# A change to a kernel

A Trainium2 kernel in Tile. Each change is traced through the code before it is run; then its result is given, and at the end why.

## The inputs

The reference program's inputs, by name, type and shape:

~~~text
x: float32 [128, 64, 128]
cond_1024: float32 [128, 128]
ctx_1024: float32 [128, 64, 128]
L0_xcond_adaln_w: float32 [128, 768]
L0_xcond_adaln_b: float32 [768]
L0_xcond_qkv_w: float32 [128, 384]
L0_xcond_qkv_b: float32 [384]
L0_xcond_sa_proj_w: float32 [128, 128]
L0_xcond_sa_proj_b: float32 [128]
L0_xcond_q_w: float32 [128, 128]
L0_xcond_q_b: float32 [128]
L0_xcond_kv_w: float32 [128, 256]
L0_xcond_kv_b: float32 [256]
L0_xcond_ca_proj_w: float32 [128, 128]
L0_xcond_ca_proj_b: float32 [128]
L0_xcond_fc1_w: float32 [128, 512]
L0_xcond_fc1_b: float32 [512]
L0_xcond_fc2_w: float32 [512, 128]
L0_xcond_fc2_b: float32 [128]
L1_xcond_Wq: float32 [128, 128]
L1_xcond_bq: float32 [128]
L1_xcond_Wkv: float32 [128, 256]
L1_xcond_bkv: float32 [256]
L1_xcond_Wp: float32 [128, 128]
L1_xcond_bp: float32 [128]
L1_xcond_Wss_q: float32 [128, 256]
L1_xcond_bss_q: float32 [256]
L1_xcond_Wss_kv: float32 [128, 256]
L1_xcond_bss_kv: float32 [256]
L2_xcond_W_mod: float32 [128, 768]
L2_xcond_b_mod: float32 [768]
L2_xcond_W_qkv: float32 [128, 384]
L2_xcond_b_qkv: float32 [384]
L2_xcond_W_proj: float32 [128, 128]
L2_xcond_b_proj: float32 [128]
L2_xcond_W_qc: float32 [128, 128]
L2_xcond_b_qc: float32 [128]
L2_xcond_W_kvc: float32 [128, 256]
L2_xcond_b_kvc: float32 [256]
L2_xcond_W_cproj: float32 [128, 128]
L2_xcond_b_cproj: float32 [128]
L2_xcond_W_mlp1: float32 [128, 512]
L2_xcond_b_mlp1: float32 [512]
L2_xcond_W_mlp2: float32 [512, 128]
L2_xcond_b_mlp2: float32 [128]
L3_xcond_ln_gamma: float32 [128]
L3_xcond_ln_beta: float32 [128]
L3_xcond_Wq: float32 [128, 128]
L3_xcond_Wk: float32 [128, 128]
L3_xcond_Wv: float32 [128, 128]
L3_xcond_router_W: float32 [384, 3]
L3_xcond_router_b: float32 [3]
L3_xcond_e_w1: float32 [3, 384, 256]
L3_xcond_e_b1: float32 [3, 256]
L3_xcond_e_w2: float32 [3, 256, 128]
L3_xcond_e_b2: float32 [3, 128]
L3_xcond_gate_w1: float32 [384, 128]
L3_xcond_gate_b1: float32 [128]
L3_xcond_gate_w2: float32 [128, 128]
L3_xcond_gate_b2: float32 [128]
L3_xcond_out_w: float32 [128, 128]
L3_xcond_out_b: float32 [128]
~~~

## The kernel

This version passes the check below. Parts that the changes do not touch are left out, as marked.

~~~python
from contextlib import ExitStack
import concourse.bass as bass
import concourse.tile as tile
from concourse import mybir
from concourse.bass import ts
from concourse.masks import make_identity
from concourse._compat import with_exitstack
F32 = mybir.dt.float32
AF = mybir.ActivationFunctionType
ALU = mybir.AluOpType
AX = mybir.AxisListType
PSUM = bass.MemoryType.PSUM
P = 128
NST = 16
TT = 4
NB = 8
L = 64
NT = TT * P
# ... lines 19 to 29 left out
_ROW = {}
for _name, _n in _VECS:
    _ROW[_name] = sum(n for _, n in _VECS[: len(_ROW)])
# ... lines 33 to 45 left out
_RAW = [
    "x", "cond_1024", "ctx_1024", *_WTS,
    "L0_xcond_ca_proj_b", "L1_xcond_bp", "L2_xcond_b_cproj", "L3_xcond_router_b", "L3_xcond_e_b2",
]
@with_exitstack
def tile_kernel(ctx: ExitStack, tc: tile.TileContext, a: dict, out: bass.AP):
    nc = tc.nc
    V, S, G, T = nc.vector, nc.scalar, nc.gpsimd, nc.tensor
    cp = ctx.enter_context(tc.tile_pool(name="cp", bufs=1))
    def const(shape, name):
        return cp.tile(shape, F32, tag=name, name=name)
# ... lines 57 to 59 left out
    cond = const([P, P], "cond")
    nc.sync.dma_start(cond, a["cond_1024"])
    vec_rows = const([_NVEC, P], "vec_rows")
    nc.scalar.dma_start(vec_rows, a["vecs"])
    mask = const([P, 4], "mask")
    nc.scalar.dma_start(mask, a["mask"])
    w = {}
    def load_weights(prefix, pool=cp):
        for name, (k, n) in _WTS.items():
            if name.startswith(prefix):
                t = pool.tile([P, k, n], F32, tag=name, name=name)
                src = a[name]
                if len(src.shape) == 3:
                    src = src.rearrange("e c n -> (e c) n")
                nc.sync.dma_start(t, src.rearrange("(k p) n -> p k n", p=P))
                w[name] = t
    xs = [const([P, TT, P], f"x{s}") for s in range(NST)]
    def load_groups(which):
        for s in which:
            nc.sync.dma_start(xs[s], x_d[s])
    load_weights("L0_xcond_adaln")
    load_groups((0, 1))
    load_weights(("L0_xcond_qkv", "L0_xcond_sa"))
    load_groups((2, 3))
    load_weights(("L0_xcond_q_", "L0_xcond_kv", "L0_xcond_ca", "L0_xcond_f"))
    load_groups(range(4, NST))
    load_weights("L1")
    load_weights("L2")
    load_weights(("L3_xcond_W", "L3_xcond_r", "L3_xcond_g", "L3_xcond_o"))
    row_bias = {}
    for name, n in (("L0_xcond_ca_proj_b", P), ("L1_xcond_bp", P), ("L2_xcond_b_cproj", P), ("L3_xcond_router_b", 3)):
        t = const([P, n], name)
        nc.scalar.dma_start(t, a[name].rearrange("(o n) -> o n", o=1).broadcast_to([P, n]))
        row_bias[name] = t
    e_b2 = const([3, P], "e_b2")
    nc.scalar.dma_start(e_b2, a["L3_xcond_e_b2"])
    ident = const([P, P], "ident")
# ... lines 97 to 112 stand in the diff
    scT = const([P, P], "scT")
    mods = {}
    def col(name, i=0):
# ... lines 116 to 181 stand in the diff
        return t.rearrange("p (b l) -> p b l", b=NB)
    ctx_rs = {eps: const([P, NST, TT], f"ctx_rs{i}") for i, eps in enumerate((1e-5, 1e-6))}
    ctx_nb = {eps: const([P, NST, TT], f"ctx_nb{i}") for i, eps in enumerate((1e-5, 1e-6))}
    def stats(pool, src, mv):
        st = pool.tile([P, TT, 6], F32, tag="st", name="st")
        for t in range(TT):
            V.bn_stats(st[:, t, :], src[:, t, :])
# ... lines 189 to 193 left out
    def power(rs, mv, eps):
        G.tensor_scalar(rs, mv[:, :, 1], eps, 1.0, ALU.add, ALU.mult)
        G.tensor_tensor(rs, rs, nhalf, ALU.pow)
        return rs
    def stats_of(pool, src, eps):
        mv = pool.tile([P, TT, 2], F32, tag="mv", name="mv")
        stats(pool, src, mv)
        return mv, inv_std(pool, mv, eps)
    def transposed(psum, src):
        ps = psum.tile([P, 512], F32, tag="mm", name="psT")
        for t in range(TT):
            T.transpose(ps[:, ts(t, P)], src[:, t, :], ident)
        return ps
    def modulated(pool, ps, name, scale, shift, s, tag="xm"):
        xm = pool.tile([P, NT], F32, tag=tag, name=tag)
        V.tensor_tensor(by_batch(xm), by_batch(ps), mod(name, scale, s), ALU.mult)
        G.tensor_tensor(by_batch(xm), by_batch(xm), mod(name, shift, s), ALU.add)
        return xm
    def modulated_by_act(pool, ps, name, scale, shift, s, tag="xm"):
        xm = pool.tile([P, NT], F32, tag=tag, name=tag)
        for b in range(NB):
            k = NB * s + b
            S.activation(
                xm[:, ts(b, L)], ps[:, ts(b, L)], AF.Identity,
                bias=mods[name][:, shift, k : k + 1], scale=mods[name][:, scale, k : k + 1],
            )
        return xm
    def normed_by_pool(pool, src, mv, rs, tag):
        nmu = pool.tile([P, TT], F32, tag="nmu" + tag, name="nmu")
        G.tensor_scalar(nmu, mv[:, :, 0], -1.0, 0.0, ALU.mult, ALU.add)
        xn = pool.tile([P, TT, P], F32, tag=tag, name=tag)
        for t in range(TT):
            G.tensor_scalar(
                xn[:, t, :], src[:, t, :], nmu[:, t : t + 1], rs[:, t : t + 1], ALU.add, ALU.mult
            )
        return xn
    def copied(pool, ps, tag):
        t = pool.tile([P, NT], F32, tag=tag, name=tag)
        S.copy(t, ps)
        return t
    turn = [0]
    def prepare(pools, at):
        pool, psum = pools[:2]
        s, layer = at["s"], at["layer"]
        eps = 1e-5 if layer == "L1c" else 1e-6
        cross = layer[2] == "c"
        if cross:
            c = pool.tile([P, TT, P], F32, tag="c", name="c", bufs=3)
            nc.sync.dma_start(c, ctx_d[s])
        yield
        mv, rs = stats_of(pool, xs[s], eps)
        yield
        xn = normed_by_pool(pool, xs[s], mv, rs, "xn")
# ... lines 247 to 253 stand in the diff
                        bias=ctx_nb[eps][:, s, t : t + 1], scale=ctx_rs[eps][:, s, t : t + 1],
                    )
        yield
        if layer == "L1c":
            kv_in = modulated_by_act(pool, transposed(psum, cn), "L1_xcond_Wss_kv", 0, 1, s, "cm")
        elif cross:
            kv_in = copied(pool, transposed(psum, cn), "cm")
        else:
            q_in = kv_in = modulated_by_act(pool, transposed(psum, xn), at["wmod"], 1, 0, s)
# ... lines 263 to 265 left out
        elif layer == "L1c":
            q_in = modulated(pool, transposed(psum, xn), "L1_xcond_Wss_q", 0, 1, s)
        else:
            q_in = copied(pool, transposed(psum, xn), "xm")
        yield
        pk = psum.tile([P, 512], F32, tag="mm", name="pk")
        T.matmul(pk, at["wk"], kv_in, start=True, stop=True)
        kT = pool.tile([P, NT], F32, tag="kT", name="kT")
        S.activation(kT, pk, AF.Identity, bias=at["bk"])
        i = turn[0] % 2
        turn[0] += 1
        vbd = vbds[i]
        kbd = pool.tile([P, 4, NB, L], F32, tag="kbd", name="kbd")
        for j in range(4):
            G.tensor_scalar(
                kbd[:, j], by_batch(kT), mask[:, j : j + 1], 1.0, ALU.mult, ALU.mult
            )
        yield
        pq = psum.tile([P, 512], F32, tag="mm", name="pq")
        T.matmul(pq, at["wq"], q_in, start=True, stop=True)
        qT = pool.tile([P, NT], F32, tag="qT", name="qT")
# ... lines 287 to 289 left out
        pvv = psum.tile([P, NB, L], F32, tag="mm", name="pvv")
        for b in range(NB):
            for j in range(2):
                T.matmul(
                    pvv[ts(j, L), b, :], kv_in[:, ts(b, L)], wv_pair[:, j],
# ... lines 295 to 297 left out
        S.copy(vbd[0:L, :, :, 0:HD], pv4[0:L])
        S.copy(vbd[L:P, :, :, HD : 2 * HD], pv4[L:P])
        at.update(qT=qT, kbd=kbd, vbd=vbd)
    def scores(pools, at, u):
        pool, _, psc, _ = pools
        qT, kbd = at["qT"], at["kbd"]
        sc = psc.tile([P, 4, 512], F32, tag="sc", name="sc")
# ... lines 305 to 317 left out
        V.tensor_tensor(
            e, sc.rearrange("p g (m k) -> p (g m) k", k=L),
            mx.unsqueeze(2).broadcast_to([P, 32, L]), ALU.subtract,
        )
        return e
    def turned(pools, e, eT, gg):
        pp = pools[3].tile([P, 2, 512], F32, tag="pt", name="pp")
        e6 = e.rearrange("p (g t i j) k -> p g t i (j k)", g=4, t=2, i=2)
        for g2 in range(2):
            for i in range(2):
                for t2 in range(2):
                    for h in range(2):
                        T.transpose(
                            pp[:, h, ts(4 * g2 + 2 * i + t2, L)],
                            e6[ts(h, L), 2 * gg + g2, t2, i], ident[ts(h, L), ts(h, L)],
                        )
        S.activation(eT[:, gg], pp, AF.Exp, scale=HD ** -0.5)
    def weighted(pools, at, u, eT):
        pool, psum = pools[:2]
        po = psum.tile([P, 2, 256], F32, tag="mm", name="po")
        e7 = eT.rearrange("p a h (g i t q) -> p a h g i t q", g=2, i=2, t=2)
        for i in range(2):
            for t2 in range(2):
                for h in range(2):
                    for g in range(4):
                        T.matmul(
                            po[ts(g, 32), i, ts(2 * t2 + h, L)],
                            at["vbd"][:, 4 * u + 2 * t2 + h, 2 * g + i, :],
# ... lines 346 to 348 left out
        if u == 0:
            at["o"] = pool.tile([P, 2, NT], F32, tag="o", name="o")
        S.copy(at["o"][:, :, ts(u, 256)], po)
    def finish(pools, at):
        pool, psum = pools[:2]
        s, o = at["s"], at["o"]
        cross = at["layer"][2] == "c"
        sums = dp.tile([16, NT], F32, tag="sums", name="sums", bufs=2)
        for g in range(4):
            nc.sync.dma_start(
                sums[ts(g, 4), :].rearrange("(i j) t -> j i t", i=2),
                o[32 * g + 16 : 32 * g + 18, :, :],
            )
        rc = pool.tile([P, L], F32, tag="rc", name="rc")
        nc.sync.dma_start(rc, sums.rearrange("h (c t) -> (h c) t", t=L))
        for g in range(4):
            nc.sync.dma_start(o[32 * g + 16 : 32 * g + 32, 0, :], o[32 * g : 32 * g + 16, 1, :])
        yield
# ... lines 367 to 373 stand in the diff
            for i in range(2):
                t = pool.tile([P, TT, P], F32, tag=f"gt{i}", name="gt")
                for h in range(2):
                    r = gates[at["wp"]][i].rearrange("(s t h) c -> s h t c", t=TT, h=2)[s, h]
# ... lines 378 to 384 stand in the diff
        yield
        py = psum.tile([P, TT, P], F32, tag="mm", name="py")
        for t in range(TT):
            T.matmul(py[:, t, :], oT[:, ts(t, P)], w[at["wp"]][:, 0], start=True, stop=True)
        if cross:
            V.tensor_add(xs[s], xs[s], py)
        else:
            y = pool.tile([P, TT, P], F32, tag="y", name="y")
            V.tensor_tensor(y, py, gt[0], ALU.mult)
            G.tensor_tensor(xs[s], xs[s], y, ALU.add)
    def attend(pools, ats):
        n = len(ats)
        prep = [prepare(pools, at) for at in ats]
        fin = [finish(pools, at) for at in ats]
# ... lines 399 to 409 stand in the diff
            )
            if u == 0:
                go(prep, i + 4)
            if now:
                now["e"] = scores(pools, now["at"], now["u"])
            if last:
                last["eT"] = pools[0].tile([P, 2, 2, 512], F32, tag="eT", name="eT")
                turned(pools, last["e"], last["eT"], 0)
            if past:
                weighted(pools, past["at"], past["u"], past["eT"])
            if u == 0:
                go(fin, i - 3)
                go(prep, i + 1)
            else:
                go(prep, i + 1)
            if last:
                turned(pools, last["e"], last["eT"], 1)
            if u == 0:
                go(prep, i + 2)
                go(fin, i - 2)
                go(prep, i + 3)
            else:
                go(prep, i + 1)
                go(prep, i + 2)
# ... lines 434 to 439 stand in the diff
                "L0s": ("L0_xcond_adaln_w", "L0_xcond_qkv_w", "L0_xcond_qkv_b", "L0_xcond_sa_proj_w"),
                "L2s": ("L2_xcond_W_mod", "L2_xcond_W_qkv", "L2_xcond_b_qkv", "L2_xcond_W_proj"),
            }[layer]
            m = w[wqkv][:, 0]
            return dict(
                s=s, layer=layer, wmod=wmod, wp=wp, wq=m[:, 0:P], bq=col(bqkv, 0),
                wk=m[:, P : 2 * P], bk=col(bqkv, 1), wv=m[:, 2 * P : 3 * P],
            )
        wq, bq, wkv, bkv, wp = {
            "L0c": (
                "L0_xcond_q_w", "L0_xcond_q_b", "L0_xcond_kv_w", "L0_xcond_kv_b",
                "L0_xcond_ca_proj_w",
            ),
            "L1c": ("L1_xcond_Wq", "L1_xcond_bq", "L1_xcond_Wkv", "L1_xcond_bkv", "L1_xcond_Wp"),
            "L2c": (
                "L2_xcond_W_qc", "L2_xcond_b_qc", "L2_xcond_W_kvc", "L2_xcond_b_kvc",
                "L2_xcond_W_cproj",
            ),
        }[layer]
        m = w[wkv][:, 0]
        return dict(
# ... lines 461 to 475 stand in the diff
        stats(pool, c, mv)
        nmu = pool.tile([P, TT], F32, tag="nmuc", name="nmuc")
        G.tensor_scalar(nmu, mv[:, :, 0], -1.0, 0.0, ALU.mult, ALU.add)
# ... lines 479 to 499 stand in the diff
            V.scalar_tensor_tensor(
                by_batch(d["y"]), by_batch(d["py"]), col(b2), mod(wmod, 5, d["s"]),
                ALU.add, ALU.mult,
            )
        def leave(d):
            pt = psum.tile([P, 512], F32, tag="mm", name="psB")
            for t in range(TT):
                T.transpose(pt[:, ts(t, P)], d["y"][:, ts(t, P)], ident)
            V.tensor_add(xs[d["s"]], xs[d["s"]], pt.rearrange("p (t c) -> p t c", t=TT))
        ds = [dict(s=s) for s in range(NST)]
# ... lines 510 to 519 stand in the diff
            go(enter, j + 1)
            go(hidden, j, 1)
            go(output, j - 1, 1)
# ... lines 523 to 661 stand in the diff
        def sb(shape, tag, bufs=2):
            return pool.tile(shape, F32, tag=tag, name=tag, bufs=bufs)
        def load(d):
            s = d["s"]
            d["c"] = sb([P, TT, P], "c", 3)
            nc.sync.dma_start(d["c"], ctx_d[s])
            d["mv"], d["rs"] = stats_of(pool, xs[s], 1e-5)
        def norm(d):
            d["xn"] = normed_by_pool(pool, xs[d["s"]], d["mv"], d["rs"], "xn")
        def nx(d):
            ps = transposed(pmm, d["xn"])
            d["nx"] = sb([P, NT], "nx", 3)
            S.activation(
                d["nx"], ps, AF.Identity, bias=col("L3_xcond_ln_beta"),
                scale=col("L3_xcond_ln_gamma"),
            )
        def context(d):
            ps = transposed(pmm, d["c"])
            d["cT"] = sb([P, NT], "cT")
# ... lines 681 to 687 stand in the diff
            ps = mm("psc")[:, : TT * L].rearrange("p (t k) -> p t k", t=TT)
            for t in range(TT):
                for h in range(2):
                    r = ts(2 * t + h, L)
                    T.matmul(ps[ts(h, L), t, :], d["qT"][:, r], d["cT"][:, r], start=True, stop=True)
            mx = sb([P, TT], "mx")
            V.tensor_reduce(mx, ps, AX.X, ALU.max)
            e = d["e"] = sb([P, TT, L], "e")
            V.tensor_tensor(e, ps, mx.unsqueeze(2).broadcast_to([P, TT, L]), ALU.subtract)
        def weights(d):
            e = d["e"]
            S.activation(e, e, AF.Exp, scale=P ** -0.5)
# ... lines 700 to 706 stand in the diff
                    pd[r, :, r], e[r], sm[r].unsqueeze(2).broadcast_to([L, TT, L]), ALU.mult
                )
        def turn_weights(d):
            ps = transposed(pmm, d["pd"])
            d["pT"] = sb([P, NT], "pT")
            S.copy(d["pT"], ps)
        def evidence(d):
            ps = mm("pu")
            for t in range(TT):
                T.matmul(
                    ps[:, ts(t, P)], d["c"][:, t, :], d["pT"][:, ts(t, P)], start=True, stop=True
                )
            d["u"] = sb([P, NT], "u", 3)
            S.copy(d["u"], ps)
        def router(d):
            ps = mm("pr")
# ... lines 723 to 735 stand in the diff
            T.transpose(ps[:, 0:P], d["lgT"].rearrange("p h l -> p (h l)"), ident)
            lv = ps[:, 0:P].rearrange("p (t e) -> p t e", t=TT)[:, :, 0:3]
            lm = sb([P, TT], "lm")
            V.tensor_reduce(lm, lv, AX.X, ALU.max)
            d["lg"] = sb([P, TT, 3], "lg")
            V.tensor_tensor(d["lg"], lv, lm.unsqueeze(2).broadcast_to([P, TT, 3]), ALU.subtract)
        def shares(d):
            lg = d["lg"]
            S.activation(lg, lg, AF.Exp)
# ... lines 745 to 751 stand in the diff
        def turn_shares(d):
            ps = mm("pp")
            T.transpose(ps[:, 0:P], d["pr"].rearrange("p t e -> p (t e)"), ident)
            d["prT"] = sb([P, P], "prT")
            S.copy(d["prT"], ps[:, 0:P])
# ... lines 757 to 772 stand in the diff
        def gate(d):
            ps = mm("pg")
            for t in range(TT):
                T.matmul(
                    ps[:, ts(t, P)], d[6][:, ts(t, P)], w["L3_xcond_gate_w2"][:, 0],
                    start=True, stop=True,
                )
# ... lines 780 to 786 stand in the diff
            d["acc"] = sb([P, TT, P], "acc")
        def output(d, t):
            po = po_pool.tile([P, 4, P], F32, tag="po", name="po")
            for ex in range(3):
# ... lines 791 to 799 stand in the diff
                V.scalar_tensor_tensor(
                    acc, po[:, ex, :], d["pr"][:, t, ex : ex + 1], acc, ALU.mult, ALU.add
                )
            V.tensor_add(acc, po[:, 3, :], acc)
        def store(d):
            acc = d["acc"]
            G.tensor_tensor(acc, acc, d["g"], ALU.mult)
            G.tensor_tensor(acc, acc, xs[d["s"]], ALU.add)
            nc.sync.dma_start(out_d[d["s"]], acc)
        ds = [dict(s=s) for s in range(NST)]
        def go(f, j, *more):
            if 0 <= j < NST:
                f(ds[j], *more)
        go(load, 0)
        go(norm, 0)
        go(load, 1)
        for j in range(-2, NST):
            a_, b_, c_ = j, j + 1, j + 2
            go(norm, c_ + 1)
# ... lines 819 to 821 left out
            go(nx, c_)
# ... lines 823 to 843 left out
    with ExitStack() as stack:
        pool = stack.enter_context(tc.tile_pool(name="wk", bufs=2))
        pmm = stack.enter_context(tc.tile_pool(name="mm", bufs=3, space=PSUM))
        ph_pool = stack.enter_context(tc.tile_pool(name="ph", bufs=3, space=PSUM))
        po_pool = stack.enter_context(tc.tile_pool(name="po", bufs=2, space=PSUM))
        with tc.manual_schedule():
            layer_3(pool, pmm, ph_pool, po_pool)
def kernel(**inputs):
# ... lines 852 to 866 left out
    shape = given["x"].shape
# ... lines 868 to 872 left out
~~~

## The check

Each version is built for the chip and then run in the instruction-level simulator with its race detector on. The run must end, and the outputs must be finite and agree with the reference within bounds. A version can fail by a data race, a semaphore race, a deadlock, NaN or inf, wrong values, a read of memory that it has not written, or a refusal by the build. The simulator fills memory that was never written with NaN and refuses most reads of bytes that still belong to an earlier tile. Tile gives a tile its slot at its first write; tiles of one tag take their slots in the order in which the code first writes them, while other ready work may be reordered; a deadlock over slots is found when the kernel is built.

## Change 1, to the kernel above

~~~diff
--- before.py
+++ after.py
@@ -97,16 +97,22 @@
     make_identity(nc, ident)
     nhalf = const([P, TT], "nhalf")
     G.memset(nhalf, -0.5)
-    masked = ExitStack()
-    mp = masked.enter_context(tc.tile_pool(name="mp", bufs=1))
+    stack = ExitStack()
+    mp = stack.enter_context(tc.tile_pool(name="mp", bufs=1))
     dp = ctx.enter_context(tc.tile_pool(name="dp", bufs=1, space=bass.MemoryType.DRAM))
-    vbds = []
-    for i in range(2):
-        t = mp.tile([P, NB, 8, 32], F32, tag=f"vbd{i}", name=f"vbd{i}")
+    pools = (
+        stack.enter_context(tc.tile_pool(name="wk", bufs=2)),
+        stack.enter_context(tc.tile_pool(name="mm", bufs=2, space=PSUM)),
+        stack.enter_context(tc.tile_pool(name="sc", bufs=1, space=PSUM)),
+        stack.enter_context(tc.tile_pool(name="pt", bufs=1, space=PSUM)),
+    )
+    def mm(name):
+        return pools[1].tile([P, 512], F32, tag="mm", name=name)
+    vbds = [mp.tile([P, NB, 8, 32], F32, tag=f"vbd{i}", name=f"vbd{i}") for i in range(2)]
+    def clear(t):
         G.memset(t, 0.0)
         G.memset(t[0:L, :, :, 16:17], 1.0)
         G.memset(t[L:P, :, :, 17:18], 1.0)
-        vbds.append(t)
     vec = const([P, _NVEC], "vec")
     vec1 = const([P, _NVEC], "vec1")
     condT = const([P, P], "condT")
@@ -116,66 +122,65 @@
         r = _ROW[name] + i
         return vec[:, r : r + 1]
     proj_bias = {}
-    def modulations(ps0, *which):
-        for wname, bname, n, scales in which:
-            m = const([P, n, P], "mod_" + wname)
-            for i in range(n):
-                pm = ps0.tile([P, 512], F32, tag="ps", name="pm")
-                T.matmul(pm[:, :P], w[wname][:, 0, ts(i, P)], scT, start=True, stop=True)
+    def modulations(wname, bname, n, scales):
+        mods[wname] = const([P, n, P], "mod_" + wname)
+        def part(which):
+            pm = mm("pm")
+            for j, i in enumerate(which):
+                T.matmul(pm[:, ts(j, P)], w[wname][:, 0, ts(i, P)], scT, start=True, stop=True)
+            for j, i in enumerate(which):
                 r = _ROW[bname] + i
                 b = (vec1 if i in scales else vec)[:, r : r + 1]
-                V.tensor_scalar_add(m[:, i, :], pm[:, :P], b)
-            mods[wname] = m
-    def folded_column(ps0, wp, bp, bv, i):
-        pb = ps0.tile([P, 512], F32, tag="ps", name="pb")
+                V.tensor_scalar_add(mods[wname][:, i, :], pm[:, ts(j, P)], b)
+        return [lambda q=q: part(range(q, min(q + 2, n))) for q in range(0, n, 2)]
+    def folded_column(wp, bp, bv, i):
+        pb = mm("pb")
         T.matmul(pb[:, 0:1], w[wp][:, 0], col(bv, i), start=True, stop=True)
         t = const([P, 1], "pb_" + wp)
         V.tensor_add(t, pb[:, 0:1], col(bp))
         proj_bias[wp] = t
     gates = {}
-    def gate_table(ps0, wmod, wp):
+    def gate_table(wmod, wp):
         table = dp.tile([2, P, P], F32, tag="gate_" + wp, name="gate_" + wp)
         rows = const([P, 2, P], "gate_rows")
         gb = const([P, P], "gate_bias")
         V.tensor_scalar_mul(gb, mods[wmod][:, 2, :], proj_bias[wp])
+        pg = mm("pg")
         for i, src in enumerate((mods[wmod][:, 2, :], gb)):
-            pg = ps0.tile([P, 512], F32, tag="ps", name="pg")
-            T.transpose(pg[:, :P], src, ident)
-            V.tensor_copy(rows[:, i, :], pg[:, :P])
+            T.transpose(pg[:, ts(i, P)], src, ident)
+        V.tensor_copy(rows, pg[:, 0 : 2 * P].rearrange("p (i c) -> p i c", i=2))
         nc.sync.dma_start(table.rearrange("i b c -> b i c"), rows)
         gates[wp] = table
-    def folded_row(ps0, wp, bp, bv):
+    def folded_row(wp, bp, bv):
         bvs = const([P, P], "bvs")
         V.tensor_copy(bvs, col(bv, 1).broadcast_to([P, P]))
-        pb = ps0.tile([P, 512], F32, tag="ps", name="pb")
+        pb = mm("pb")
         T.matmul(pb[:, :P], bvs, w[wp][:, 0], start=True, stop=True)
         V.tensor_add(row_bias[bp], row_bias[bp], pb[:, :P])
         proj_bias[wp] = row_bias[bp]
-    with tc.tile_pool(name="ps0", bufs=2, space=PSUM) as ps0:
-        pc = ps0.tile([P, 512], F32, tag="ps", name="pc")
+    def condition():
+        pc = mm("pc")
         T.transpose(pc[:, :P], cond, ident)
         V.tensor_copy(condT, pc[:, :P])
         S.activation(scT, pc[:, :P], AF.Silu)
-        pv = ps0.tile([P, 512], F32, tag="ps", name="pv")
+        pv = mm("pv")
         T.transpose(pv[:, :_NVEC], vec_rows, ident[:_NVEC, :_NVEC])
         V.tensor_copy(vec, pv[:, :_NVEC])
         V.tensor_scalar_add(vec1, vec, 1.0)
-        modulations(ps0, ("L0_xcond_adaln_w", "L0_xcond_adaln_b", 6, (1, 4)))
-        folded_column(ps0, "L0_xcond_sa_proj_w", "L0_xcond_sa_proj_b", "L0_xcond_qkv_b", 2)
-        gate_table(ps0, "L0_xcond_adaln_w", "L0_xcond_sa_proj_w")
-        folded_row(ps0, "L0_xcond_ca_proj_w", "L0_xcond_ca_proj_b", "L0_xcond_kv_b")
-    def later_layers():
-        with tc.tile_pool(name="ps0", bufs=4, space=PSUM) as ps0:
-            modulations(
-                ps0,
-                ("L1_xcond_Wss_q", "L1_xcond_bss_q", 2, (0,)),
-                ("L1_xcond_Wss_kv", "L1_xcond_bss_kv", 2, (0,)),
-                ("L2_xcond_W_mod", "L2_xcond_b_mod", 6, (1, 4)),
-            )
-            folded_column(ps0, "L2_xcond_W_proj", "L2_xcond_b_proj", "L2_xcond_b_qkv", 2)
-            gate_table(ps0, "L2_xcond_W_mod", "L2_xcond_W_proj")
-            folded_row(ps0, "L1_xcond_Wp", "L1_xcond_bp", "L1_xcond_bkv")
-            folded_row(ps0, "L2_xcond_W_cproj", "L2_xcond_b_cproj", "L2_xcond_b_kvc")
+    first_mods = modulations("L0_xcond_adaln_w", "L0_xcond_adaln_b", 6, (1, 4))
+    def first_tables():
+        folded_column("L0_xcond_sa_proj_w", "L0_xcond_sa_proj_b", "L0_xcond_qkv_b", 2)
+        gate_table("L0_xcond_adaln_w", "L0_xcond_sa_proj_w")
+        folded_row("L0_xcond_ca_proj_w", "L0_xcond_ca_proj_b", "L0_xcond_kv_b")
+    later_tables = [
+        *modulations("L1_xcond_Wss_kv", "L1_xcond_bss_kv", 2, (0,)),
+        *modulations("L1_xcond_Wss_q", "L1_xcond_bss_q", 2, (0,)),
+        *modulations("L2_xcond_W_mod", "L2_xcond_b_mod", 6, (1, 4)),
+        lambda: folded_row("L1_xcond_Wp", "L1_xcond_bp", "L1_xcond_bkv"),
+        lambda: folded_column("L2_xcond_W_proj", "L2_xcond_b_proj", "L2_xcond_b_qkv", 2),
+        lambda: gate_table("L2_xcond_W_mod", "L2_xcond_W_proj"),
+        lambda: folded_row("L2_xcond_W_cproj", "L2_xcond_b_cproj", "L2_xcond_b_kvc"),
+    ]
     def mod(name, i, s):
         return mods[name][:, i, ts(s, NB)].unsqueeze(2).broadcast_to([P, NB, L])
     def by_batch(t):
@@ -247,7 +252,7 @@
         if cross:
             cn = c
             if layer != "L0c":
-                cn = pool.tile([P, TT, P], F32, tag="cn", name="cn")
+                cn = pool.tile([P, TT, P], F32, tag="cn", name="cn", bufs=1)
                 for t in range(TT):
                     S.activation(
                         cn[:, t, :], c[:, t, :], AF.Identity,
@@ -367,7 +372,7 @@
         V.reciprocal(rc, rc)
         recs = dp.tile([16, NT], F32, tag="recs", name="recs", bufs=2)
         nc.sync.dma_start(recs.rearrange("h (c t) -> (h c) t", t=L), rc)
-        rb = pool.tile([P, NT], F32, tag="rb", name="rb")
+        rb = pool.tile([P, NT], F32, tag="rb", name="rb", bufs=1)
         nc.sync.dma_start(rb, recs.unsqueeze(1).broadcast_to([16, HD, NT]))
         if not cross:
             gt = []
@@ -378,7 +383,7 @@
                     nc.sync.dma_start(t[ts(h, L)], r.unsqueeze(0).broadcast_to([L, TT, P]))
                 gt.append(t)
         yield
-        oT = pool.tile([P, NT], F32, tag="oT", name="oT")
+        oT = pool.tile([P, NT], F32, tag="oT", name="oT", bufs=1)
         G.tensor_tensor(oT, o[:, 0, :], rb, ALU.mult)
         bias = proj_bias[at["wp"]].unsqueeze(1).broadcast_to([P, TT, P]) if cross else gt[1]
         G.tensor_tensor(xs[s], xs[s], bias, ALU.add)
@@ -399,11 +404,16 @@
         def go(gens, i):
             if 0 <= i < n:
                 next(gens[i], None)
-        for i, parts in enumerate((8, 5, 3, 2)):
-            for _ in range(parts):
+        def ahead(*which):
+            for i in which:
                 go(prep, i)
+        heads = [
+            lambda: ahead(0, 1, 2, 0, 1, 0, 1),
+            lambda: ahead(0, 0, 0, 0, 0),
+            lambda: ahead(2, 1, 1, 2, 3, 3),
+        ]
         halves = [dict(at=at, u=u) for at in ats for u in range(2)]
-        for k in range(2 * n + 6):
+        def step(k):
             i, u = divmod(k, 2)
             now, last, past = (
                 halves[k - d] if 0 <= k - d < 2 * n else None for d in range(3)
@@ -434,6 +444,7 @@
                 go(fin, i - 1)
                 go(fin, i - 2)
                 go(prep, i + 4)
+        return heads, [lambda k=k: step(k) for k in range(2 * n + 5)]
     def attention_of(s, layer):
         if layer[2] == "s":
             wmod, wqkv, bqkv, wp = {
@@ -461,15 +472,8 @@
             s=s, layer=layer, wp=wp, wq=w[wq][:, 0], bq=col(bq), wk=m[:, 0:P], bk=col(bkv, 0),
             wv=m[:, P : 2 * P],
         )
-    def mlp(wmod, w1, b1, w2, b2, beside=None):
-        with ExitStack() as stack:
-            pool = stack.enter_context(tc.tile_pool(name="wk", bufs=2))
-            psum = stack.enter_context(tc.tile_pool(name="mm", bufs=3, space=PSUM))
-            ph_pool = stack.enter_context(tc.tile_pool(name="ph", bufs=3, space=PSUM))
-            py_pool = stack.enter_context(tc.tile_pool(name="py", bufs=2, space=PSUM))
-            with tc.manual_schedule():
-                mlp_loop(pool, psum, ph_pool, py_pool, wmod, w1, b1, w2, b2, beside)
-    def measure_context(pool, s):
+    def measure_context(s):
+        pool = pools[0]
         c = pool.tile([P, TT, P], F32, tag="c", name="c", bufs=3)
         nc.sync.dma_start(c, ctx_d[s])
         mv = pool.tile([P, TT, 2], F32, tag="mvc", name="mvc")
@@ -479,21 +483,26 @@
         for eps in ctx_rs:
             rs = power(ctx_rs[eps][:, s], mv, eps)
             G.tensor_tensor(ctx_nb[eps][:, s], nmu, rs, ALU.mult)
-    def mlp_loop(pool, psum, ph_pool, py_pool, wmod, w1, b1, w2, b2, beside):
+    def mlp(wmod, w1, b1, w2, b2, beside):
+        pool, psum, psc, ppt = pools
         def measure(d):
             d["mv"], d["rs"] = stats_of(pool, xs[d["s"]], 1e-6)
         def norm(d):
             d["xn"] = normed_by_pool(pool, xs[d["s"]], d["mv"], d["rs"], "xn")
         def enter(d):
             d["xm"] = modulated(pool, transposed(psum, d["xn"]), wmod, 4, 3, d["s"])
-            d["h"] = pool.tile([P, 4, NT], F32, tag="h", name="h")
+            d["h"] = pool.tile([P, 4, NT], F32, tag="e", name="h")
         def hidden(d, f):
-            ph = ph_pool.tile([P, 512], F32, tag="ph", name="ph")
+            if f == 0:
+                d["ph"] = psc.tile([P, 4, 512], F32, tag="sc", name="ph")
+            ph = d["ph"][:, f]
             T.matmul(ph, w[w1][:, 0, ts(f, P)], d["xm"], start=True, stop=True)
             S.activation(d["h"][:, f, :], ph, AF.Gelu_apprx_tanh, bias=col(b1, f))
         def output(d, f):
             if f == 0:
-                d["py"] = py_pool.tile([P, 512], F32, tag="py", name="py")
+                if not pys:
+                    pys.append(ppt.tile([P, 2, 512], F32, tag="pt", name="py"))
+                d["py"] = pys[0][:, d["s"] % 2]
             T.matmul(d["py"], w[w2][:, f, :], d["h"][:, f, :], start=f == 0, stop=f == 3)
         def gate(d):
             d["y"] = pool.tile([P, NT], F32, tag="y", name="y")
@@ -510,10 +519,12 @@
         def go(f, j, *more):
             if 0 <= j < NST:
                 f(ds[j], *more)
-        go(measure, 0)
-        go(norm, 0)
-        go(measure, 1)
-        for j in range(-1, NST + 2):
+        pys = []
+        def head():
+            go(measure, 0)
+            go(norm, 0)
+            go(measure, 1)
+        def turn(j):
             go(norm, j + 2)
             go(hidden, j, 0)
             go(output, j - 1, 0)
@@ -523,139 +534,205 @@
             go(measure, j + 3)
             go(hidden, j, 2)
             go(output, j - 1, 2)
-            if beside and 0 <= j < NST:
-                beside(pool, j)
+            if 0 <= j < NST:
+                beside(j)
             go(hidden, j, 3)
             go(output, j - 1, 3)
             go(leave, j - 2)
             go(gate, j - 1)
-    def attention_pools(stack):
-        pool = stack.enter_context(tc.tile_pool(name="wk", bufs=2))
-        psum = stack.enter_context(tc.tile_pool(name="mm", bufs=2, space=PSUM))
-        psc = stack.enter_context(tc.tile_pool(name="sc", bufs=1, space=PSUM))
-        ppt = stack.enter_context(tc.tile_pool(name="pt", bufs=1, space=PSUM))
-        return pool, psum, psc, ppt
-    groups = range(NST)
-    with ExitStack() as stack:
-        pools = attention_pools(stack)
-        with tc.manual_schedule():
-            attend(pools, [attention_of(s, layer) for layer in ("L0s", "L0c") for s in groups])
-    later_layers()
-    mlp(
-        "L0_xcond_adaln_w", "L0_xcond_fc1_w", "L0_xcond_fc1_b", "L0_xcond_fc2_w", "L0_xcond_fc2_b",
-        measure_context,
-    )
-    with ExitStack() as stack:
-        pools = attention_pools(stack)
-        with tc.manual_schedule():
-            attend(
-                pools, [attention_of(s, layer) for layer in ("L1c", "L2s", "L2c") for s in groups]
-            )
-    masked.close()
-    keep = ctx.enter_context(tc.tile_pool(name="keep", bufs=1))
-    load_weights("L3_xcond_e", keep)
-    def kept(shape, name):
-        return keep.tile(shape, F32, tag=name, name=name)
-    g_b2 = kept([P, P], "g_b2")
-    r = _ROW["L3_xcond_gate_b2"]
-    nc.scalar.dma_start(g_b2, a["vecs"][r : r + 1, :].broadcast_to([P, P]))
-    out_b = kept([1, P], "out_b")
-    r = _ROW["L3_xcond_out_b"]
-    nc.scalar.dma_start(out_b, a["vecs"][r : r + 1, :])
-    r_b = kept([P, 1], "r_b")
-    V.memset(r_b, 0.0)
-    for t in range(TT):
-        nc.scalar.dma_start(
-            r_b[32 * t : 32 * t + 3, :], a["L3_xcond_router_b"].rearrange("(n o) -> n o", o=1)
-        )
-    three = kept([1, TT, 32], "three")
-    V.memset(three, 0.0)
-    V.memset(three[:, :, 0:3], 1.0)
-    b2p = kept([P, TT, 32], "b2p")
-    V.memset(b2p, 0.0)
-    rw = kept([P, 3, 32], "rw")
-    V.memset(rw, 0.0)
-    V.tensor_copy(rw[:, 0, 0:3], w["L3_xcond_router_W"][:, 0, :])
-    V.tensor_copy(rw[:, 2, 0:3], w["L3_xcond_router_W"][:, 2, :])
-    w_qk = kept([P, P], "w_qk")
-    w_ev = kept([P, 3, 256], "w_ev")
-    w_gev = kept([P, P], "w_gev")
-    w_2o = kept([P, 6, P], "w_2o")
-    b_2o = kept([P, TT, P], "b_2o")
-    V.memset(b_2o, 0.0)
-    ab = kept([P, 7, P], "ab")
-    ra = kept([P, NST, 2], "ra")
-    pds, prs = [], []
-    for i in range(2):
-        t = kept([P, TT, P], f"pd{i}")
-        G.memset(t, 0.0)
-        pds.append(t)
-        t = kept([P, TT, 32], f"pr{i}")
-        G.memset(t, 0.0)
-        prs.append(t)
-    with tc.tile_pool(name="ps3", bufs=2, space=PSUM) as ps3, tc.tile_pool(
-        name="tmp", bufs=2
-    ) as tmp:
-        def ps():
-            return ps3.tile([P, 512], F32, tag="ps", name="ps")
-        def turned_weight(src, tag):
-            p = ps()
-            T.transpose(p[:, :P], src, ident)
-            t = tmp.tile([P, P], F32, tag=tag, name=tag)
-            V.tensor_copy(t, p[:, :P])
-            return t
-        wqT = turned_weight(w["L3_xcond_Wq"][:, 0], "wqT")
-        wkT = turned_weight(w["L3_xcond_Wk"][:, 0], "wkT")
-        p = ps()
-        T.matmul(p[:, :P], wqT, wkT, start=True, stop=True)
-        V.tensor_copy(w_qk, p[:, :P])
-        wvT = turned_weight(w["L3_xcond_Wv"][:, 0], "wvT")
+        return head, [lambda j=j: turn(j) for j in range(-1, NST + 2)]
+    def kept(shape, name, tag=None):
+        return cp.tile(shape, F32, tag=tag or name, name=name)
+    k3 = {}
+    def l3_loads():
+        pool = pools[0]
+        e_w1 = a["L3_xcond_e_w1"].rearrange("e (k p) n -> p e k n", p=P)
+        k3["w_1"] = kept([P, 3, 256], "w_1", "L0_xcond_adaln_w")
+        k3["raw1"] = pool.tile([P, 6, 256], F32, tag="kbd", name="raw1")
         for ex in range(3):
-            p = ps()
-            T.matmul(p[:, :256], wvT, w["L3_xcond_e_w1"][:, 3 * ex + 1, :], start=True, stop=True)
-            V.tensor_copy(w_ev[:, ex, :], p[:, :256])
-        p = ps()
-        T.matmul(p[:, :P], wvT, w["L3_xcond_gate_w1"][:, 1, :], start=True, stop=True)
-        V.tensor_copy(w_gev, p[:, :P])
-        p = ps()
-        T.matmul(p[:, :3], wvT, w["L3_xcond_router_W"][:, 1, :], start=True, stop=True)
-        V.tensor_copy(rw[:, 1, 0:3], p[:, :3])
-        for q in range(6):
-            w2T = turned_weight(w["L3_xcond_e_w2"][:, q, :], "w2T")
-            p = ps()
-            T.matmul(p[:, :P], w2T, w["L3_xcond_out_w"][:, 0], start=True, stop=True)
-            V.tensor_copy(w_2o[:, q, :], p[:, :P])
-        p = ps()
-        T.transpose(p[:, :3], e_b2, ident[0:3, 0:3])
-        V.tensor_copy(b2p[:, :, 0:3], p[:, 0:3].unsqueeze(1).broadcast_to([P, TT, 3]))
-        p = ps()
+            nc.sync.dma_start(k3["raw1"][:, 2 * ex : 2 * ex + 2], e_w1[:, ex, 1:3])
+        k3["raw2"] = pool.tile([P, 6, P], F32, tag="eT", name="raw2")
+        nc.sync.dma_start(
+            k3["raw2"], a["L3_xcond_e_w2"].rearrange("e (k p) n -> p (e k) n", p=P)
+        )
+        for ex in range(3):
+            nc.sync.dma_start(k3["w_1"][:, ex], e_w1[:, ex, 0])
+        r = _ROW["L3_xcond_gate_b2"]
+        k3["g_b2"] = kept([P, P], "g_b2")
+        nc.sync.dma_start(k3["g_b2"], a["vecs"][r : r + 1, :].broadcast_to([P, P]))
+        r = _ROW["L3_xcond_out_b"]
+        k3["out_b"] = kept([1, P], "out_b")
+        nc.sync.dma_start(k3["out_b"], a["vecs"][r : r + 1, :])
+        k3["r_b"] = kept([P, 1], "r_b")
+        G.memset(k3["r_b"], 0.0)
+        for t in range(TT):
+            nc.sync.dma_start(
+                k3["r_b"][32 * t : 32 * t + 3, :],
+                a["L3_xcond_router_b"].rearrange("(n o) -> n o", o=1),
+            )
+        k3["three"] = kept([1, TT, 32], "three")
+        G.memset(k3["three"], 0.0)
+        G.memset(k3["three"][:, :, 0:3], 1.0)
+        k3["b2p"] = kept([P, TT, 32], "b2p")
+        G.memset(k3["b2p"], 0.0)
+        k3["rw"] = kept([P, 3, 32], "rw")
+        G.memset(k3["rw"], 0.0)
+        k3["b_2o"] = kept([P, TT, P], "b_2o", "L0_xcond_fc1_w")
+        G.memset(k3["b_2o"], 0.0)
+        for i in range(2):
+            k3[f"pd{i}"] = kept([P, TT, P], f"pd{i}", ("L0_xcond_fc2_w", "L0_xcond_qkv_w")[i])
+            G.memset(k3[f"pd{i}"], 0.0)
+            k3[f"pr{i}"] = kept([P, TT, 32], f"pr{i}")
+            G.memset(k3[f"pr{i}"], 0.0)
+        k3["w_qk"] = kept([P, P], "w_qk")
+        k3["w_gev"] = kept([P, P], "w_gev")
+        k3["w_ev"] = kept([P, 3, 256], "w_ev", "L2_xcond_W_mod")
+        k3["w_2o"] = kept([P, 6, P], "w_2o", "mod_L0_xcond_adaln_w")
+        k3["ab"] = kept([P, 7, P], "ab")
+        k3["ra"] = kept([P, NST, 2], "ra")
+    def l3_turned():
+        p = mm("ps")
+        for i, n in enumerate("qkv"):
+            T.transpose(p[:, ts(i, P)], w["L3_xcond_W" + n][:, 0], ident)
+        T.transpose(p[:, 3 * P : 3 * P + 3], e_b2, ident[0:3, 0:3])
+        k3["wT"] = pools[0].tile([P, 3, P], F32, tag="oT", name="wT", bufs=1)
+        V.tensor_copy(k3["wT"], p[:, 0 : 3 * P].rearrange("p (i c) -> p i c", i=3))
+        V.tensor_copy(
+            k3["b2p"][:, :, 0:3], p[:, 3 * P : 3 * P + 3].unsqueeze(1).broadcast_to([P, TT, 3])
+        )
+    def l3_small():
+        p, wT, rw = mm("ps"), k3["wT"], k3["rw"]
+        T.matmul(p[:, 0:P], wT[:, 0], wT[:, 1], start=True, stop=True)
         T.matmul(
-            p[:, :P], b2p.rearrange("p t e -> p (t e)"), w["L3_xcond_out_w"][:, 0],
+            p[:, P : 2 * P], wT[:, 2], w["L3_xcond_gate_w1"][:, 1, :], start=True, stop=True
+        )
+        T.matmul(
+            p[:, 2 * P : 2 * P + 3], wT[:, 2], w["L3_xcond_router_W"][:, 1, :],
+            start=True, stop=True,
+        )
+        V.tensor_copy(k3["w_qk"], p[:, 0:P])
+        V.tensor_copy(k3["w_gev"], p[:, P : 2 * P])
+        V.tensor_copy(rw[:, 1, 0:3], p[:, 2 * P : 2 * P + 3])
+        V.tensor_copy(rw[:, 0, 0:3], w["L3_xcond_router_W"][:, 0, :])
+        V.tensor_copy(rw[:, 2, 0:3], w["L3_xcond_router_W"][:, 2, :])
+    def l3_evidence(exs):
+        p = mm("ps")
+        for i, ex in enumerate(exs):
+            T.matmul(
+                p[:, ts(i, 256)], k3["wT"][:, 2], k3["raw1"][:, 2 * ex, :], start=True, stop=True
+            )
+        for i, ex in enumerate(exs):
+            V.tensor_copy(k3["w_ev"][:, ex, :], p[:, ts(i, 256)])
+    def l3_second(qs, part):
+        p, n = mm("ps"), len(qs)
+        if part == 0:
+            for i, q in enumerate(qs):
+                T.transpose(p[:, ts(i, P)], k3["raw2"][:, q, :], ident)
+            k3["w2T"] = pools[0].tile([P, 4, P], F32, tag="o", name="w2T")
+            dst = k3["w2T"][:, 0:n]
+        else:
+            for i, q in enumerate(qs):
+                T.matmul(
+                    p[:, ts(i, P)], k3["w2T"][:, i], w["L3_xcond_out_w"][:, 0],
+                    start=True, stop=True,
+                )
+            dst = k3["w_2o"][:, qs[0] : qs[0] + n]
+        V.tensor_copy(dst, p[:, 0 : n * P].rearrange("p (i c) -> p i c", i=n))
+    def l3_bias():
+        p = mm("ps")
+        T.matmul(
+            p[:, :P], k3["b2p"].rearrange("p t e -> p (t e)"), w["L3_xcond_out_w"][:, 0],
             start=True, stop=False,
         )
-        T.matmul(p[:, :P], three.rearrange("p t e -> p (t e)"), out_b, start=False, stop=True)
+        T.matmul(
+            p[:, :P], k3["three"].rearrange("p t e -> p (t e)"), k3["out_b"],
+            start=False, stop=True,
+        )
         for t in range(TT):
-            V.tensor_copy(b_2o[ts(t, 32), t, :], p[ts(t, 32), :P])
-        for q in range(7):
-            p = ps()
+            V.tensor_copy(k3["b_2o"][ts(t, 32), t, :], p[ts(t, 32), :P])
+    def l3_anchor(qs):
+        p = mm("ps")
+        for i, q in enumerate(qs):
             if q < 6:
-                lhs = w["L3_xcond_e_w1"][:, 3 * (q // 2) + 2, ts(q % 2, P)]
-                b = col("L3_xcond_e_b1", q)
+                lhs = k3["raw1"][:, 2 * (q // 2) + 1, ts(q % 2, P)]
             else:
-                lhs, b = w["L3_xcond_gate_w1"][:, 2, :], col("L3_xcond_gate_b1")
-            T.matmul(p[:, :P], lhs, condT, start=True, stop=True)
-            V.tensor_scalar_add(ab[:, q, :], p[:, :P], b)
-        p = ps()
+                lhs = w["L3_xcond_gate_w1"][:, 2, :]
+            T.matmul(p[:, ts(i, P)], lhs, condT, start=True, stop=True)
+        for i, q in enumerate(qs):
+            b = col("L3_xcond_e_b1", q) if q < 6 else col("L3_xcond_gate_b1")
+            V.tensor_scalar_add(k3["ab"][:, q, :], p[:, ts(i, P)], b)
+    def l3_router():
+        p = mm("ps")
         for t in range(TT):
             T.matmul(
-                p[ts(t, 32), 0:32], rw[:, 2, :],
+                p[ts(t, 32), 0:32], k3["rw"][:, 2, :],
                 condT.rearrange("c (s b) -> c s b", b=NB)[:, :, 2 * t : 2 * t + 2],
                 start=True, stop=True,
             )
-        V.tensor_scalar_add(ra.rearrange("p s b -> p (s b)"), p[:, 0:32], r_b)
-    mlp(
-        "L2_xcond_W_mod", "L2_xcond_W_mlp1", "L2_xcond_b_mlp1", "L2_xcond_W_mlp2", "L2_xcond_b_mlp2",
-    )
+        V.tensor_scalar_add(k3["ra"].rearrange("p s b -> p (s b)"), p[:, 0:32], k3["r_b"])
+    l3_parts = [
+        l3_loads, l3_turned, l3_small, lambda: l3_evidence((0, 1)), lambda: l3_evidence((2,)),
+        lambda: l3_second((0, 1, 2, 3), 0), lambda: l3_second((0, 1, 2, 3), 1),
+        lambda: l3_second((4, 5), 0), lambda: l3_second((4, 5), 1), l3_bias,
+        lambda: l3_anchor((0, 1)), lambda: l3_anchor((2, 3)), lambda: l3_anchor((4, 5, 6)),
+        l3_router,
+    ]
+    groups = range(NST)
+    def stages():
+        first, steps_1 = attend(
+            pools, [attention_of(s, layer) for layer in ("L0s", "L0c") for s in groups]
+        )
+        second, steps_2 = attend(
+            pools, [attention_of(s, layer) for layer in ("L1c", "L2s", "L2c") for s in groups]
+        )
+        def beside_0(j):
+            measure_context(j)
+            if j < len(later_tables):
+                later_tables[j]()
+        def beside_2(j):
+            if j == 0 or 0 < j - 2 < len(l3_parts):
+                l3_parts[max(j - 2, 0)]()
+        head_0, turns_0 = mlp(
+            "L0_xcond_adaln_w", "L0_xcond_fc1_w", "L0_xcond_fc1_b", "L0_xcond_fc2_w",
+            "L0_xcond_fc2_b", beside_0,
+        )
+        head_2, turns_2 = mlp(
+            "L2_xcond_W_mod", "L2_xcond_W_mlp1", "L2_xcond_b_mlp1", "L2_xcond_W_mlp2",
+            "L2_xcond_b_mlp2", beside_2,
+        )
+        last = 4
+        def side_by_side(xs_, ys_):
+            for i in range(max(len(xs_), len(ys_))):
+                for z in (xs_, ys_):
+                    if i < len(z):
+                        z[i]()
+        condition()
+        clear(vbds[0])
+        first[0]()
+        clear(vbds[1])
+        first_mods[0]()
+        first[1]()
+        first[2]()
+        steps_1[0]()
+        first_mods[1]()
+        first_mods[2]()
+        first_tables()
+        for f in steps_1[1:-last]:
+            f()
+        head_0()
+        side_by_side(steps_1[-last:], turns_0[:last])
+        for f in turns_0[last:-2]:
+            f()
+        side_by_side(second, turns_0[-2:])
+        for f in steps_2[:-last]:
+            f()
+        head_2()
+        side_by_side(steps_2[-last:], turns_2[:last])
+        for f in turns_2[last:]:
+            f()
+    with tc.manual_schedule():
+        stages()
+    stack.close()
     def layer_3(pool, pmm, ph_pool, po_pool):
         def mm(name):
             return pmm.tile([P, 512], F32, tag="mm", name=name)
@@ -681,7 +758,7 @@
             S.copy(d["cT"], ps)
         def queries(d):
             ps = mm("pq")
-            T.matmul(ps, w_qk, d["nx"], start=True, stop=True)
+            T.matmul(ps, k3["w_qk"], d["nx"], start=True, stop=True)
             d["qT"] = sb([P, NT], "qT")
             S.copy(d["qT"], ps)
         def score(d):
@@ -700,7 +777,7 @@
             sm = sb([P, TT], "sm")
             V.tensor_reduce(sm, e, AX.X, ALU.add)
             V.reciprocal(sm, sm)
-            pd = d["pd"] = pds[d["s"] % 2]
+            pd = d["pd"] = k3["pd%d" % (d["s"] % 2)]
             for h in range(2):
                 r = ts(h, L)
                 G.tensor_tensor(
@@ -723,13 +800,13 @@
             for i, src in enumerate((d["nx"], d["u"])):
                 for t in range(TT):
                     T.matmul(
-                        ps[ts(t, 32), 0:P], rw[:, i, :], src[:, ts(t, P)],
+                        ps[ts(t, 32), 0:P], k3["rw"][:, i, :], src[:, ts(t, P)],
                         start=i == 0, stop=i == 1,
                     )
             d["lgT"] = sb([P, 2, L], "lgT")
             V.tensor_tensor(
                 d["lgT"], ps[:, 0:P].rearrange("p (h l) -> p h l", h=2),
-                ra[:, d["s"], :].unsqueeze(2).broadcast_to([P, 2, L]), ALU.add,
+                k3["ra"][:, d["s"], :].unsqueeze(2).broadcast_to([P, 2, L]), ALU.add,
             )
         def logits(d):
             ps = mm("pl")
@@ -745,7 +822,7 @@
             lm = sb([P, TT], "ls")
             V.tensor_reduce(lm, lg, AX.X, ALU.add)
             V.reciprocal(lm, lm)
-            pr = d["pr"] = prs[d["s"] % 2]
+            pr = d["pr"] = k3["pr%d" % (d["s"] % 2)]
             V.tensor_tensor(
                 pr[:, :, 0:3], lg, lm.unsqueeze(2).broadcast_to([P, TT, 3]), ALU.mult
             )
@@ -757,16 +834,16 @@
         def hidden(d, q):
             ps = ph_pool.tile([P, 512], F32, tag="ph", name="ph")
             if q < 6:
-                wn = w["L3_xcond_e_w1"][:, 3 * (q // 2), ts(q % 2, P)]
-                we = w_ev[:, q // 2, ts(q % 2, P)]
+                wn = k3["w_1"][:, q // 2, ts(q % 2, P)]
+                we = k3["w_ev"][:, q // 2, ts(q % 2, P)]
             else:
-                wn, we = w["L3_xcond_gate_w1"][:, 0, :], w_gev
+                wn, we = w["L3_xcond_gate_w1"][:, 0, :], k3["w_gev"]
             T.matmul(ps, wn, d["nx"], start=True, stop=False)
             T.matmul(ps, we, d["u"], start=False, stop=True)
             h = sb([P, NT], f"h{q}")
             V.tensor_tensor(
                 by_batch(h), by_batch(ps),
-                ab[:, q, ts(d["s"], NB)].unsqueeze(2).broadcast_to([P, NB, L]), ALU.add,
+                k3["ab"][:, q, ts(d["s"], NB)].unsqueeze(2).broadcast_to([P, NB, L]), ALU.add,
             )
             S.activation(h, h, AF.Silu)
             d[q] = h
@@ -780,7 +857,7 @@
             g = d["g"] = sb([P, TT, P], "g")
             V.tensor_tensor(
                 g, ps.rearrange("p (t c) -> p t c", t=TT),
-                g_b2.unsqueeze(1).broadcast_to([P, TT, P]), ALU.add,
+                k3["g_b2"].unsqueeze(1).broadcast_to([P, TT, P]), ALU.add,
             )
             S.activation(g, g, AF.Tanh, scale=0.5)
             G.tensor_scalar(g, g, 0.5, 0.5, ALU.mult, ALU.add)
@@ -791,9 +868,9 @@
                 for r in range(2):
                     q = 2 * ex + r
                     T.matmul(
-                        po[:, ex, :], d[q][:, ts(t, P)], w_2o[:, q, :], start=r == 0, stop=r == 1
+                        po[:, ex, :], d[q][:, ts(t, P)], k3["w_2o"][:, q, :], start=r == 0, stop=r == 1
                     )
-            T.matmul(po[:, 3, :], d["prT"], b_2o[:, t, :], start=True, stop=True)
+            T.matmul(po[:, 3, :], d["prT"], k3["b_2o"][:, t, :], start=True, stop=True)
             acc = d["acc"][:, t, :]
             S.activation(acc, po[:, 0, :], AF.Identity, scale=d["pr"][:, t, 0:1])
             for ex in (1, 2):
~~~

### Trace

1. Hunks, in order.
- 97: one `stack` opens `mp`, `wk`, and PSUM pools `mm` (2 banks), `sc` (4), `pt` (2); `clear(t)` holds the vbd memsets.
- 116: setup pieces become closures on tag "mm"; two 128-column results share a bank.
- 247, 367, 378: `cn`, `rb`, `oT` get `bufs=1`.
- 399, 434: `attend` returns three heads and 2n+5 steps.
- 461–523: `mlp` uses shared pools; `h` takes tag "e", `ph` tag "sc", `py` halves of one "pt" tile.
- 523–661: L3 setup becomes `l3_parts`; some kept tiles share old weight tags; `stages()` orders everything.
- 681–791: layer 3 reads `k3[...]`.

2. PSUM capacity. 2 + 4 + 2 = 8 banks of 2 KiB, exactly the memory. `stack.close()` precedes the layer 3 pools (3+3+2).

3. SBUF space, close enough to add. Shapes from the uses, weights taken with K=128 blocks:
- x: 16·2048 = 32768. Weights: L0 11264, L1 4096, L2 11264, L3 without e about 4130; 30754.
- Other constants (cond, vec_rows, biases, ident, vec, condT, scT, ctx_*, mods 8192, gate_*, bvs): about 16480.
- New kept under own tags: 512·6 (g_b2, out_b, three, b2p, w_qk, w_gev) + rw 384 + r_b 32 + pr 1024 + ab 3584 + ra 128 = 8224. `pd1` raises the qkv tag from 1536 to 2048: +512.
- mp: 16384.
- wk: c 6144; xn, xm, cm, kT, qT, y 6·4096; cn, rb, oT 3·2048; kbd, e, eT 3·16384; o 8192; gt0, gt1 8192; rc 512; together 102912, plus about 1000 of small ones.
Sum is near 209000 against about 208 KiB. `_WTS`, `_VECS` and some tiles are left out, so this is an estimate; it fits by roughly 3.8 KB.

4. Do the heads advance each generator as far as before? `ahead(0,1,2,0,1,0,1)`, then five of 0, then `(2,1,1,2,3,3)`: prep 0 gets 8, prep 1 gets 3+2=5, prep 2 gets 1+2=3, prep 3 gets 2. That matches (8,5,3,2).

5. Does the shorter loop lose the last `finish` chunk? `finish` has three yields, so four calls. For item a they come at k=2a+3 (`go(fin, i - 1)`), 2a+4, 2a+5, 2a+6 (`go(fin, i - 3)`). With a=n-1 the last is k=2n+4, the last value of `range(2 * n + 5)`.

6. Single-slot `oT` and `rb`. `rb(a)` is written at 2a+4 and read at 2a+5; `rb(a+1)` comes at 2a+6. `oT(a)` is written at 2a+5 and read at 2a+6; `oT(a+1)` comes at 2a+7. Neither overlaps. Later `wT` takes the oT slot at j=3 of the second mlp, after steps ended beside j=2.

7. Single-slot `cn`. Steady state: chunk 3 of prep a writes it at i=a-3, u=0 (`go(prep, i + 3)`); chunk 4 reads it at i=a-2, u=0 through `go(prep, i + 2)`, which precedes that step's `go(prep, i + 3)`. One live tile.
The head differs. In `second[0]` the items are L1c, so both preps take the `layer != "L0c"` branch, and the order 0,1,2,0,1,0,1 makes prep 1 write `cn(1)` while `transposed(psum, cn)` of `cn(0)` stands only in `second[1]`. Is that a cycle? `cn(1)` is written by ACT and needs the PE transposes of `cn(0)` to finish. Those need `cn(0)` (earlier ACT work), `ident`, and an "mm" slot. Between them stands turn 16: `output(15, f)` reads h finished in turn 15, `leave(14)` frees its bank through a vector add, `gate(15)` is vector work. No `hidden` runs at j=16, so no ACT instruction lies there. PE therefore reaches the transposes without anything after `cn(1)` on ACT; the release arrives and ACT resumes. With each engine in its own order, this is a stall and no cycle. Only a builder that insists on granting slots in one global code order would refuse it; that behaviour of `tc.manual_schedule()` is not printed, and the stated reordering of other ready work speaks against it.

8. Other head tags. `mv` and `rs`: items 0 and 1 live, two slots, read by chunk 3 before prep 2's chunk 2. `xn`: two live. `c`: three loaded, three slots; c(3) follows the read of c(0). These fit in code order.

9. "e", "sc", "pt" across the seams. In attention the last `scores` is k=2n-1, the last `turned` k=2n, the last `weighted` k=2n+1. The mlp's turn -1 runs after step 2n+1, and `hidden(0, 0)` after 2n+2, so sc and e are done; `py` is first written in turn 1. `pys` keeps one tile until `gate(15)` in turn 16, before `steps_2`. `d["py"]` alternates banks by s%2, and `start=f == 0` clears bits only in its own bank.

10. Do mlp turns read unfinished `xs`? During the overlap turn 2 measures group 5; `finish` then works on groups 14 and 15. Group 15 is measured at turn 12. At the other end, heads read xs[0..3] while `leave(14)` and `leave(15)` remain: different tiles.

11. First reads. `first_mods[0]` writes parts 0 and 1; `first[1]`'s chunk 4 needs scale 1 and shift 0. Parts 2–5 and `first_tables()` follow step 0; gates are first read at k=4. `later_tables` holds 1+1+3+4 = 9 pieces, j=0..8; column, then gate table, in order. `clear(vbds[1])` precedes `first[1]`.

12. L3 parts. `j == 0` runs part 0; j=3..15 run parts 1..13: all 14. `raw1` holds k=1 at 2ex and k=2 at 2ex+1, as `l3_evidence` and `l3_anchor` index it. `raw1`, `raw2`, `w2T` fit in kbd (8192), eT (8192), o (4096).
Shared tags: adaln_w is last read by `first_mods`, fc1/fc2 by mlp 0, qkv_w by L0s, W_mod by `later_tables`, mod_L0 by mlp 0; all precede l3_loads, so each slot is released.

13. Several groups per bank. The Trainium skill on PSUM says `first_mm` clears bits, not data. Each packed matmul is complete by itself, and `l3_bias` accumulates straight after its start into the same columns. Widths: 512, 387, 384, all within one bank. The copies read PSUM on vector, which is allowed; the memsets on G touch SBUF only.

14. Weighing. No data fault shows. The riskiest access is the write of `cn(1)` with one slot in `second[0]`; it closes because turn 16 gives ACT nothing that the transposes of `cn(0)` in `ahead(0, 0, 0, 0, 0)` depend on. Second is the narrow SBUF sum. The forecast is a pass, with a build-time slot deadlock as the main alternative.

Verdict before the run: it passes the check (chance of passing: 66 in 100).

### Result

The version passed the check. It also gave the right result on a Trainium2 chip.

## Why change 1 passed

A near version deadlocked:

~~~text
DeadlockException: Deadlock detected!
Tile oT_24325 (needed by I-24326, InstTensorTensor from kernel.py::387) is waiting for a slot of tag 'oT' (without tag= or offset=, a tile's tag is its name) of pool 'wk' (bufs=1); all of that tag's slots are held by wT_24317.
If the tiles on a line above must be live at the same time, raise bufs= for their tag or give some of them another tag.
  line 946, in kernel: with _tile.TileContext(nc) as tc:
~~~

From that version to this one:

~~~diff
--- before.py
+++ after.py
@@ -675,6 +675,6 @@
         lambda: l3_second((0, 1, 2, 3), 0), lambda: l3_second((0, 1, 2, 3), 1),
         lambda: l3_second((4, 5), 0), lambda: l3_second((4, 5), 1), l3_bias,
-        lambda: l3_anchor((0, 1)), lambda: l3_anchor((2, 3)), lambda: l3_anchor((4, 5)),
-        lambda: l3_anchor((6,)), l3_router,
+        lambda: l3_anchor((0, 1)), lambda: l3_anchor((2, 3)), lambda: l3_anchor((4, 5, 6)),
+        l3_router,
     ]
     groups = range(NST)
@@ -691,6 +691,6 @@
                 later_tables[j]()
         def beside_2(j):
-            if j < len(l3_parts):
-                l3_parts[j]()
+            if j == 0 or 0 < j - 2 < len(l3_parts):
+                l3_parts[max(j - 2, 0)]()
         head_0, turns_0 = mlp(
             "L0_xcond_adaln_w", "L0_xcond_fc1_w", "L0_xcond_fc1_b", "L0_xcond_fc2_w",
@@ -701,5 +701,5 @@
             "L2_xcond_b_mlp2", beside_2,
         )
-        last = 5
+        last = 4
         def side_by_side(xs_, ys_):
             for i in range(max(len(xs_), len(ys_))):
~~~

The narrowest place is the single `oT` slot, shared by the last `oT` of `finish` and `wT` of `l3_turned`. With `range(2 * n + 5)`, the last item n-1 writes `oT` at k=2n+3 and its `py` matmuls read it at k=2n+4. `last = 4` pairs k=2n+1..2n+4 with turns j=-1..2. `if j == 0 or 0 < j - 2 < len(l3_parts)` holds `l3_turned` back to j=3, after all those steps, so `wT` is written only after the last `oT` has been read.

In the near version `last = 5` pairs k=2n..2n+4 with j=-1..3, and `l3_parts[j]()` runs `l3_turned` at j=1, between k=2n+2 and k=2n+3. `wT` takes the slot first. The message says so: I-24326, the `InstTensorTensor` writing `oT_24325`, waits while `wT_24317` holds the only slot. The other half of the cycle is likely on TensorE: the last reader of `wT`, `l3_evidence((2,))` at j=4, stands behind the `py` matmuls at k=2n+4, which need that `oT`.

The deciding rule is from the message: with `bufs=1` a tile waits until the holder of its tag releases. The new `bufs=1` on `oT` and the tag borrowed by `wT` make it bite.

The trace in hindsight. The forecast was right. Step 6 decided it: `oT` written at 2a+5 and read at 2a+6, with `wT` at j=3 after the steps that end beside j=2; step 5's call count supports it. Step 10 is false in "heads read xs[0..3] while leave(14) and leave(15) remain": only `xs[0]` and `xs[1]` are read then, since `second[2]`, which measures groups 2 and 3, runs after turn 17. Step 14 ranked `cn(1)` riskiest; the near run broke at `oT`. The result settles that the single `cn` slot in `second[0]` builds, which step 7 left to unprinted builder behaviour, and that SBUF fits, where step 3 was an estimate with `_WTS` and `_VECS` left out.

To carry over. When setup work borrows a single-slot tag of a loop that is still draining beside it, find the trip of the loop's last write and last read of that tag and check that the borrowing tile is first written after both.
